# In-place box sums in the row3 and row3v buffers, with the freed SBUF moved to the spare region and its tail preloads

A Trainium2 kernel in raw Bass, reviewed for correctness before it was run.

## The reference

~~~python
import numpy as np
import jax
import jax.numpy as jnp
def _softmax(x, axis=-1):
    return jax.nn.softmax(x, axis=axis)
def _gelu(x):
    return jax.nn.gelu(x, approximate=True)
def _silu(x):
    return jax.nn.silu(x)
def _sigmoid(x):
    return jax.nn.sigmoid(x)
def _layernorm(x, axis=-1, eps=1e-5):
    m = jnp.mean(x, axis=axis, keepdims=True)
    v = jnp.var(x, axis=axis, keepdims=True)
    return (x - m) / jnp.sqrt(v + eps)
def _scatter_add(tgt, idx, src, axis=0):
    return tgt.at[idx].add(src)
def _segment_sum(src, seg, n):
    return jax.ops.segment_sum(src, seg, n)
kernel_name = 'mk_conv_seq_d1_conv_nchw256_3f3193'
def setup_inputs(seed: int = 0):
    np.random.seed(seed)
    _w = jnp.asarray
    def _rec_inputs():
        import jax
        import jax.numpy as jnp
        _gk = jax.random.key(seed)
        x = -0.0002023 + 1 * jax.random.normal(jax.random.fold_in(_gk, 1), (32, 256, 28, 28), jnp.float32)
        return x
    x = _rec_inputs()
    def _L0_conv_setup():
        import jax, jax.numpy as jnp
        import numpy as np
        KH = KW = 9
        PAD = KH // 2
        NUM_LEVELS = 2
        ANG_LEVELS = 6
        FACBASE = 2
        NBINS = NUM_LEVELS * ANG_LEVELS
        BH, BW = (4, 3)
        EPS = 1e-05
        DN = ('NCHW', 'OIHW', 'NCHW')
        def _logpolar_masks():
            masks = np.zeros((NBINS, 1, KH, KW), np.float32)
            cy, cx = (KH // 2, KW // 2)
            two_pi = 2.0 * np.pi
            for i in range(KH):
                for j in range(KW):
                    dy, dx = (i - cy, j - cx)
                    r = np.hypot(dy, dx)
                    if r < 1.0:
                        continue
                    lev = int(np.floor(np.log(r) / np.log(FACBASE)))
                    lev = min(max(lev, 0), NUM_LEVELS - 1)
                    th = np.arctan2(dy, dx) % two_pi
                    ang = min(int(th / (two_pi / ANG_LEVELS)), ANG_LEVELS - 1)
                    masks[lev * ANG_LEVELS + ang, 0, i, j] = 1.0
            cnt = masks.sum(axis=(1, 2, 3), keepdims=True)
            return masks / np.maximum(cnt, 1.0)
        _MASKS = _logpolar_masks()
        def log_pooling(x):
            B, C, H, W = x.shape
            k = jnp.asarray(_MASKS, dtype=x.dtype)
            y = jax.lax.conv_general_dilated(x.reshape(B * C, 1, H, W), k, (1, 1), [(PAD, PAD), (PAD, PAD)], dimension_numbers=DN)
            y = y.reshape(B, C, BH, BW, H, W)
            y = y.transpose(0, 1, 4, 2, 5, 3)
            return y.reshape(B, C, BH * H, BW * W)
        key = jax.random.key(seed)
        ks = jax.random.split(key, 4)
        B, C, H, W = (32, 256, 28, 28)
        return {'x': jax.random.normal(ks[0], (B, C, H, W), jnp.float32), 'w_conv1': jax.random.normal(ks[1], (C, C, BH, BW), jnp.float32) * 0.02, 'w_center': jax.random.normal(ks[2], (C, C, 1, 1), jnp.float32) * 0.05, 'b_center': jax.random.normal(ks[3], (C,), jnp.float32) * 0.01, 'gamma': jnp.ones((C,), jnp.float32), 'beta': jnp.zeros((C,), jnp.float32)}
    _L0_conv_all = _L0_conv_setup()
    _L0_conv_in = {k: v for k, v in _L0_conv_all.items() if k in ('w_conv1', 'w_center', 'b_center', 'gamma', 'beta', )}
    del _L0_conv_all
    return {
        "x": x,
        "L0_conv_w_conv1": _L0_conv_in["w_conv1"],
        "L0_conv_w_center": _L0_conv_in["w_center"],
        "L0_conv_b_center": _L0_conv_in["b_center"],
        "L0_conv_gamma": _L0_conv_in["gamma"],
        "L0_conv_beta": _L0_conv_in["beta"],
    }
def reference(x, L0_conv_w_conv1, L0_conv_w_center, L0_conv_b_center, L0_conv_gamma, L0_conv_beta):
    import jax
    import jax.numpy as jnp
    def _L0_conv_ref(x, w_conv1, w_center, b_center, gamma, beta):
        import jax, jax.numpy as jnp
        import numpy as np
        KH = KW = 9
        PAD = KH // 2
        NUM_LEVELS = 2
        ANG_LEVELS = 6
        FACBASE = 2
        NBINS = NUM_LEVELS * ANG_LEVELS
        BH, BW = (4, 3)
        EPS = 1e-05
        DN = ('NCHW', 'OIHW', 'NCHW')
        def _logpolar_masks():
            masks = np.zeros((NBINS, 1, KH, KW), np.float32)
            cy, cx = (KH // 2, KW // 2)
            two_pi = 2.0 * np.pi
            for i in range(KH):
                for j in range(KW):
                    dy, dx = (i - cy, j - cx)
                    r = np.hypot(dy, dx)
                    if r < 1.0:
                        continue
                    lev = int(np.floor(np.log(r) / np.log(FACBASE)))
                    lev = min(max(lev, 0), NUM_LEVELS - 1)
                    th = np.arctan2(dy, dx) % two_pi
                    ang = min(int(th / (two_pi / ANG_LEVELS)), ANG_LEVELS - 1)
                    masks[lev * ANG_LEVELS + ang, 0, i, j] = 1.0
            cnt = masks.sum(axis=(1, 2, 3), keepdims=True)
            return masks / np.maximum(cnt, 1.0)
        _MASKS = _logpolar_masks()
        def log_pooling(x):
            B, C, H, W = x.shape
            k = jnp.asarray(_MASKS, dtype=x.dtype)
            y = jax.lax.conv_general_dilated(x.reshape(B * C, 1, H, W), k, (1, 1), [(PAD, PAD), (PAD, PAD)], dimension_numbers=DN)
            y = y.reshape(B, C, BH, BW, H, W)
            y = y.transpose(0, 1, 4, 2, 5, 3)
            return y.reshape(B, C, BH * H, BW * W)
        xp = log_pooling(x)
        out = jax.lax.conv_general_dilated(xp, w_conv1, (BH, BW), 'VALID', dimension_numbers=DN)
        out = out + jax.lax.conv_general_dilated(x, w_center, (1, 1), 'VALID', dimension_numbers=DN)
        out = out + b_center[None, :, None, None]
        mean = out.mean(axis=(0, 2, 3), keepdims=True)
        var = out.var(axis=(0, 2, 3), keepdims=True)
        out = (out - mean) * jax.lax.rsqrt(var + EPS)
        out = out * gamma[None, :, None, None] + beta[None, :, None, None]
        return jax.nn.relu(out + x)
    def _gn(v, G=32, eps=1e-5):
        B_, C_, H_, W_ = v.shape
        g = v.reshape(B_, G, C_ // G, H_, W_)
        m = jnp.mean(g, axis=(2, 3, 4), keepdims=True)
        s = jnp.var(g, axis=(2, 3, 4), keepdims=True)
        return ((g - m) / jnp.sqrt(s + eps)).reshape(v.shape)
    def _ln_c(v, eps=1e-6):
        m = jnp.mean(v, axis=1, keepdims=True)
        s = jnp.var(v, axis=1, keepdims=True)
        return (v - m) / jnp.sqrt(s + eps)
    def _ln_t(v, eps=1e-5):
        m = jnp.mean(v, axis=-1, keepdims=True)
        s = jnp.var(v, axis=-1, keepdims=True)
        return (v - m) / jnp.sqrt(s + eps)
    def _to_tokens(v):
        B_, C_, H_, W_ = v.shape
        return v.reshape(B_, C_, H_ * W_).transpose(0, 2, 1)
    def _from_tokens(t, like):
        B_, C_, H_, W_ = like.shape
        return t.transpose(0, 2, 1).reshape(B_, C_, H_, W_)
    x = _L0_conv_ref(x, L0_conv_w_conv1, L0_conv_w_center, L0_conv_b_center, L0_conv_gamma, L0_conv_beta)
    return x
_drawn_inputs = setup_inputs
def setup_inputs(seed=0):
    import zlib
    import numpy as np
    out = dict(_drawn_inputs(seed))
    spreads = {'L0_conv_gamma': (1.0, 0.2), 'L0_conv_beta': (0.0, 0.1)}
    factors = {}
    for name, (base, spread) in spreads.items():
        noise = np.random.default_rng([zlib.crc32(name.encode()), seed]).standard_normal(out[name].shape)
        drawn = base * np.exp(spread * noise) if base else spread * noise
        out[name] = jnp.asarray(drawn.astype(out[name].dtype))
    for name, factor in factors.items():
        out[name] = (out[name] * factor).astype(out[name].dtype)
    return out
~~~

## The kernel before

This version passed the check below.

~~~python
from contextlib import ExitStack
import concourse.bass as bass
import numpy as np
from concourse import mybir
def conv_bn_relu_program(nc, x, x_wide, w_raw, b_center, gamma, beta, out, y_dram):
    F32 = mybir.dt.float32
    F32R = mybir.dt.float32r
    ALU = mybir.AluOpType
    ACT = mybir.ActivationFunctionType
    AXIS_X = mybir.AxisListType.X
    IMAGES, P, CH, W, H = x.shape
    EDGE, RIM = 2, 4
    TALL_PITCH = H + 2 * RIM
    CHANNELS = P * CH
    HW = H * W
    U = W // 2
    HALF = U * H
    EPS = 1e-5
    SHORTER = HALF - U
    TALL = H + 2
    RAW_A, RAW_C, RAW_D, RAW_F, RAW_MID, RAW_OUTER = 0, 1, 2, 3, 4, 7
    RAW = 13
    TAP_M1, TAP_M2, TAP_C, TAP_D, TAP_F, TAP_A, TAP_OUTER = 0, 3, 6, 7, 8, 9, 10
    TAPS = 16
    INNER_TAPS = TAP_OUTER
    GROUPS = [(TAP_M1, TAP_C, None, 0.25), (TAP_C, TAP_D, RAW_C, 1.0), (TAP_D, TAP_F, RAW_D, 0.5),
              (TAP_F, TAP_A, RAW_F, -1.0), (TAP_A, TAP_OUTER, RAW_A, -0.5),
              (TAP_OUTER, TAP_OUTER + 2, RAW_OUTER, 1.0 / 14),
              (TAP_OUTER + 2, TAPS, RAW_OUTER + 2, 1.0 / 11)]
    M_GROUP, INNER_GROUPS, FIRST_OUTER_GROUP = 1, 5, 6
    PAIRS = 3
    PAIR_PLACES = [[(1, 0), (0, 0)], [(1, 0), (0, 0)], [(0, 2), (0, 0)]]
    PAIR_SHAPE = [(U - 1, H), (U - 1, H), (U, H - 2)]
    HALF_PLANE = (U - 1) * H
    assert HALF_PLANE == U * (H - 2)
    PAIR = 4 * HALF_PLANE
    ROW3_H, ROW3V_H, BOX4_H, BOX3_H = H + 3, H + 5, H + 3, H + 4
    ROW2_H = ENDS_H = TALL_PITCH
    X_PAD = (W + 4) * H
    BANK = 512
    MBANK = 2 * CH
    ctx = ExitStack()
    with ctx:
        def sb(name, size, dt=F32):
            return ctx.enter_context(nc.sbuf_tensor(name, [P, size], dt))
        def sem(name):
            return ctx.enter_context(nc.semaphore(name))
        def view(buf, first, *dims):
            whole = buf[:, :]
            return bass.AP(whole.tensor, whole.offset + first, [list(whole.ap[0]), *map(list, dims)])
        start_of, end_of, used = {}, {}, [0]
        with ExitStack() as phase1:
            def reused(name, size, dt=F32):
                size = -(-size // 8) * 8
                start_of[name] = used[0]
                used[0] += size
                end_of[name] = used[0]
                return phase1.enter_context(nc.sbuf_tensor(name, [P, size], dt))
            w_stage = reused("w_stage", CH * RAW * CHANNELS)
            spare = reused("spare", 2 * PAIR + 4 * HALF)
            w_first = reused("w_first", 2 * TAPS * CHANNELS, F32R)
            row2 = reused("row2", (W + 3) * ROW2_H)
            row3 = reused("row3", (W + 2) * ROW3_H)
            row3v = reused("row3v", (W + 2) * ROW3V_H)
            box4 = reused("box4", (W + 2) * BOX4_H)
            box3 = reused("box3", (W + 2) * BOX3_H)
            ends = reused("ends", W * ENDS_H)
            d03 = reused("d03", 2 * U * TALL)
            INNER = 6 * HALF
            inner_split = reused("inner_split", 2 * INNER, F32R)
            w_inner = reused("w_inner", 2 * INNER_TAPS * CHANNELS, F32R)
            pooled_split = reused("pooled_split", PAIRS * 2 * PAIR, F32R)
            w_outer = reused("w_outer", 2 * (TAPS - INNER_TAPS) * CHANNELS, F32R)
        phase2 = sb("phase2", used[0])
        x_pad = sb("x_pad", CH * X_PAD)
        y_stage = sb("y_stage", CH * HW)
        m_copy = sb("m_copy", 2 * CH * HALF)
        D1, D2, VD, SD = 0, HALF, 2 * HALF, 4 * HALF
        INNER_LOW = start_of["inner_split"] + INNER
        POOLED_LOW = start_of["pooled_split"] + PAIR
        def w_part(c, lo, tap):
            if c == 0:
                return w_first, (lo * TAPS + tap) * CHANNELS
            if tap < INNER_TAPS:
                return w_inner, (lo * INNER_TAPS + tap) * CHANNELS
            return w_outer, (lo * (TAPS - INNER_TAPS) + tap - INNER_TAPS) * CHANNELS
        LAST = IMAGES - 1
        PLACE = CH * HW
        PLACES = used[0] // PLACE
        SLOTS = 1 + PLACES // 2
        assert IMAGES % SLOTS == 0
        ROUNDS = IMAGES // SLOTS
        def places_within(name):
            return end_of[name] // PLACE
        AFTER_STAGE = places_within("spare")
        AFTER_FIRST = places_within("w_first")
        AFTER_SUMS = places_within("d03")
        AFTER_INNER = places_within("w_inner")
        AFTER_PAIR = (start_of["pooled_split"] + 2 * 2 * PAIR) // PLACE
        ALL_PLACES = 2 * (SLOTS - 1)
        def tail_image(round_, d):
            return LAST if round_ == d == 0 else SLOTS * round_ + d - 1
        def y_slot(d):
            return y_stage[:, :] if d == 0 else view(phase2, 2 * (d - 1) * PLACE, (1, PLACE))
        def x_slot(d, o):
            if d == 0:
                return view(x_pad, o * X_PAD + 2 * H, (1, HW))
            return view(phase2, (2 * d - 1) * PLACE + o * HW, (1, HW))
        def x_slot_whole(d):
            if d == 0:
                return view(x_pad, 2 * H, (X_PAD, CH), (1, HW))
            return view(phase2, (2 * d - 1) * PLACE, (HW, CH), (1, HW))
        minus_pivot = sb("minus_pivot", CH)
        sums = sb("sums", 2 * CH * IMAGES)
        totals = sb("totals", 2 * CH)
        square = sb("square", CH)
        mean = sb("mean", CH)
        bias = sb("bias", CH)
        gam = sb("gam", CH)
        bet = sb("bet", CH)
        var = sb("var", CH)
        std = sb("std", CH)
        rstd = sb("rstd", CH)
        newton = sb("newton", CH)
        bn_scale = sb("bn_scale", CH)
        bn_shift = sb("bn_shift", CH)
        acc = ctx.enter_context(nc.psum_tensor("acc", [P, 8 * BANK], F32))
        params_loaded = sem("params_loaded")
        w_loaded = [[sem(f"w_loaded{c}{part}") for part in range(2)] for c in range(CH)]
        w_sums_ready = sem("w_sums_ready")
        w_moved = sem("w_moved")
        w_hi_ready = sem("w_hi_ready")
        w_lo_ready = sem("w_lo_ready")
        zeroed = sem("zeroed")
        warmed_up = sem("warmed_up")
        x_loaded = [sem(f"x_loaded{c}") for c in range(CH)]
        d_ready = sem("d_ready")
        v_ready = sem("v_ready")
        inner_hi_ready = sem("inner_hi_ready")
        inner_lo_ready = sem("inner_lo_ready")
        row2_begun = sem("row2_begun")
        row2_ready = sem("row2_ready")
        ends_begun = sem("ends_begun")
        sum_turns = sem("sum_turns")
        row3_ready = sem("row3_ready")
        row3v_ready = sem("row3v_ready")
        box4_ready = sem("box4_ready")
        box3_ready = sem("box3_ready")
        ends_ready = sem("ends_ready")
        pooled_ready = sem("pooled_ready")
        pooled_hi_ready = sem("pooled_hi_ready")
        pooled_lo_ready = sem("pooled_lo_ready")
        m_done = sem("m_done")
        inner_done = sem("inner_done")
        pooled_done = sem("pooled_done")
        m_copied = sem("m_copied")
        middle_taken = sem("middle_taken")
        y_ready = sem("y_ready")
        y_saved = sem("y_saved")
        pivot_ready = sem("pivot_ready")
        y_measured = sem("y_measured")
        bn_chain = sem("bn_chain")
        var_ready = sem("var_ready")
        std_ready = sem("std_ready")
        bn_ready = sem("bn_ready")
        tail_loaded = [sem(f"tail_loaded{d}") for d in range(SLOTS)]
        tail_x_loaded = [sem(f"tail_x_loaded{d}") for d in range(SLOTS)]
        scaled = sem("scaled")
        relu_done = sem("relu_done")
        stored = [sem(f"stored{d}") for d in range(SLOTS)]
        WARM_UP = 70
        KINDS = 2
        MOMENTS = KINDS * CH
        FREE = 1
        def wait_from_one(engine, semaphore, count):
            if isinstance(count, int) and count <= 0:
                return
            engine.wait_ge(semaphore, count)
        block = ctx.enter_context(nc.Block())
        ZEROED = 12
        @block.gpsimd
        def _(pool):
            n = 0
            for edge in (std[:, :], pooled_split[:, 0:HALF],
                         x_pad[:, 0:2 * H], x_pad[:, (W + 2) * H:X_PAD + 2 * H], x_pad[:, X_PAD + (W + 2) * H:],
                         view(d03, 0, (TALL, 2 * U), (TALL - 1, 2)),
                         view(row3, 0, (ROW3_H, W + 2)), view(row3, H + 1, (ROW3_H, W + 2), (1, 2)),
                         view(row3v, 0, (ROW3V_H, W + 2), (1, 2)), view(row3v, H + 3, (ROW3V_H, W + 2), (1, 2)),
                         view(box3, 0, (BOX3_H, W + 2)), view(box3, H + 3, (BOX3_H, W + 2))):
                if edge.dtype == F32R:
                    edge = edge.bitcast(F32)
                nc.gpsimd.memset(edge, 0.0).then_inc(zeroed, 1)
                n += 1
            assert n == ZEROED
            def add_from(image, c, buf, first_column, n_columns):
                return pool.dma_start(view(buf, 0, (1, n_columns * TALL_PITCH)),
                                      x_wide[bass.ds(image, 1), :, c, bass.ds(
                                          (first_column + EDGE) * TALL_PITCH, n_columns * TALL_PITCH)]
                                      .rearrange("n p f -> p (n f)"), accum_op=ALU.add)
            def wait_first(semaphore, count):
                pool.wait_ge(semaphore, count)
                nc.gpsimd.sem_inc(sum_turns, 1)
            def image_sums(image):
                for c in range(CH):
                    s = CH * image + c
                    wait_first(row2_begun, 16 * (s + 1))
                    add_from(image, c, row2, -1, W + 3).then_inc(row2_ready, 16)
                    wait_first(ends_begun, 16 * (s + 1))
                    add_from(image, c, ends, 2, W).then_inc(ends_ready, 16)
            image_sums(0)
            with pool.Fori(1, IMAGES) as image:
                image_sums(image)
            for round_ in range(1, ROUNDS):
                for d in range(SLOTS):
                    pool.wait_ge(stored[d], 16 * round_)
                    pool.dma_start(x_slot_whole(d), x[tail_image(round_, d)].rearrange("p c w h -> p c (w h)"))\
                        .then_inc(tail_x_loaded[d], 16)
        @block.sync
        def _(sp):
            def load_x(image, c):
                sp.dma_start(view(x_pad, c * X_PAD + 2 * H, (1, HW)),
                             x[bass.ds(image, 1), :, c].rearrange("n p w h -> p (n w h)"))\
                    .then_inc(x_loaded[c], 16)
            def begin_sum(image, c, buf, n_columns, begun):
                sp.dma_start(view(buf, 0, (1, n_columns * TALL_PITCH)),
                             x_wide[bass.ds(image, 1), :, c, 0:n_columns * TALL_PITCH]
                             .rearrange("n p f -> p (n f)")).then_inc(begun, 16)
            def begin_sums(image, c):
                s = CH * image + c
                wait_from_one(sp, pooled_ready, PAIRS * s - 1)
                begin_sum(image, c, row2, W + 3, row2_begun)
                wait_from_one(sp, pooled_ready, PAIRS * s)
                begin_sum(image, c, ends, W, ends_begun)
            def load_weights(c, part):
                first, end = ((0, RAW_OUTER), (RAW_OUTER, RAW))[part]
                sp.dma_start(view(w_stage, (c * RAW + first) * CHANNELS, (1, (end - first) * CHANNELS)),
                             w_raw[:, c, first:end, :].rearrange("p k o -> p (k o)"))\
                    .then_inc(w_loaded[c][part], 16)
            def image_steps(image, first=False, last=False):
                for c in range(CH):
                    if not last:
                        sp.wait_ge(row3_ready, CH * image + c + 1)
                        sp.wait_ge(v_ready, CH * image + c + 1)
                        load_x(image + 1, c)
                    if c == 0:
                        begin_sums(image, 1)
                    elif not last:
                        begin_sums(image + 1, 0)
                    if c == 0 and not first:
                        sp.wait_ge(y_ready, CH * image + FREE)
                        sp.dma_start(y_dram[bass.ds(image - 1, 1)].rearrange("n p f -> p (n f)"),
                                     y_stage[:, :]).then_inc(y_saved, 16)
            def load_tail_y(round_, d):
                sp.dma_start(y_slot(d), y_dram[tail_image(round_, d)]).then_inc(tail_loaded[d], 16)
            def load_tail_x(round_, d):
                sp.dma_start(x_slot_whole(d), x[tail_image(round_, d)].rearrange("p c w h -> p c (w h)"))\
                    .then_inc(tail_loaded[d], 16)
            def load_places(first, end):
                for k in range(first, min(end, ALL_PLACES)):
                    (load_tail_x if k % 2 else load_tail_y)(0, 1 + k // 2)
            load_x(0, 0)
            load_weights(0, 0)
            begin_sum(0, 0, row2, W + 3, row2_begun)
            begin_sum(0, 0, ends, W, ends_begun)
            sp.wait_ge(row2_ready, 16)
            load_weights(0, 1)
            load_x(0, 1)
            load_weights(1, 0)
            load_weights(1, 1)
            for dst, src in ((bias, b_center), (gam, gamma), (bet, beta)):
                sp.dma_start(dst[:, :], src).then_inc(params_loaded, 16)
            image_steps(0, first=True)
            with sp.Fori(1, LAST - 2) as image:
                image_steps(image)
            image_steps(LAST - 2)
            sp.wait_ge(w_lo_ready, CH * len(GROUPS))
            sp.wait_ge(y_saved, 16 * (LAST - 3))
            load_places(0, 1)
            image_steps(LAST - 1)
            load_places(1, 3)
            image_steps(LAST, last=True)
            sp.wait_ge(y_saved, 16 * LAST)
            load_places(3, AFTER_STAGE)
            sp.wait_ge(pooled_done, PAIRS * (CH * IMAGES - 1))
            load_places(AFTER_STAGE, AFTER_FIRST)
            sp.wait_ge(pooled_lo_ready, PAIRS * CH * IMAGES)
            load_places(AFTER_FIRST, AFTER_SUMS)
            sp.wait_ge(inner_done, CH * IMAGES)
            load_places(AFTER_SUMS, AFTER_INNER)
            sp.wait_ge(pooled_done, PAIRS * CH * IMAGES - 1)
            load_places(AFTER_INNER, AFTER_PAIR)
            sp.wait_ge(pooled_done, PAIRS * CH * IMAGES)
            load_places(AFTER_PAIR, ALL_PLACES)
            for round_ in range(1, ROUNDS):
                for d in range(SLOTS):
                    sp.wait_ge(stored[d], 16 * round_)
                    load_tail_y(round_, d)
            for d in range(SLOTS):
                sp.wait_ge(stored[d], 16 * ROUNDS)
        @block.scalar
        def _(act):
            def split_weights(c, groups):
                for g in groups:
                    a, b, raw, factor = GROUPS[g]
                    if raw is None:
                        act.wait_ge(w_sums_ready, c + 1)
                        source = view(y_stage, 0, (1, (b - a) * CHANNELS))
                    else:
                        act.wait_ge(w_loaded[c][raw >= RAW_OUTER], 16)
                        source = view(w_stage, (c * RAW + raw) * CHANNELS, (1, (b - a) * CHANNELS))
                    dst, at = w_part(c, 0, a)
                    nc.scalar.activation(view(dst, at, (1, (b - a) * CHANNELS)), source, ACT.Copy,
                                         scale=factor).then_inc(w_hi_ready, 1)
            def split_inner(s):
                act.wait_ge(v_ready, s + 1)
                nc.scalar.activation(view(inner_split, 0, (1, SD)), view(phase2, INNER_LOW, (1, SD)), ACT.Copy)\
                    .then_inc(inner_hi_ready, 1)
                nc.scalar.activation(view(inner_split, SD, (HALF, 2), (H, U), (1, H)),
                                     view(d03, 2, (U * TALL - 2, 2), (TALL, U), (1, H)), ACT.Copy)\
                    .then_inc(inner_hi_ready, 1)
            def split_pooled(s, j):
                act.wait_ge(pooled_ready, PAIRS * s + j + 1)
                nc.scalar.activation(view(pooled_split, 2 * j * PAIR, (1, PAIR)),
                                     view(phase2, POOLED_LOW + 2 * j * PAIR, (1, PAIR)), ACT.Copy)\
                    .then_inc(pooled_hi_ready, 1)
            def copy_middle(image):
                act.wait_ge(m_done, image + 1)
                wait_from_one(act, y_measured, MOMENTS * image)
                wait_from_one(act, middle_taken, image + FREE)
                for m in range(2):
                    nc.scalar.activation(view(m_copy, m * CH * HALF, (HALF, CH), (H, U), (1, H)),
                                         view(acc, (MBANK + CH * m) * BANK, (BANK, CH), (1, U), (U, H)), ACT.Copy)\
                        .then_inc(m_copied, 1)
            def make_pivot():
                for o in range(CH):
                    act.wait_ge(y_ready, o + 1 + FREE)
                    wait_from_one(act, pivot_ready, o)
                    nc.scalar.activation(view(m_copy, 0, (1, HW)), view(y_stage, o * HW, (1, HW)), ACT.Identity,
                                         scale=-1.0 / HW, accum_out=minus_pivot[:, o:o + 1])\
                        .then_inc(pivot_ready, 1)
            def measure(image, o):
                act.wait_ge(y_ready, CH * image + o + 1 + FREE)
                act.wait_ge(pivot_ready, CH)
                for kind, function in enumerate((ACT.Identity, ACT.Square)):
                    wait_from_one(act, y_measured, MOMENTS * image + KINDS * o + kind)
                    nc.scalar.activation(view(m_copy, 0, (1, HW)), view(y_stage, o * HW, (1, HW)), function,
                                         bias=minus_pivot[:, o:o + 1],
                                         accum_out=sums[:, bass.ds((kind * CH + o) * IMAGES + image, 1)])\
                        .then_inc(y_measured, 1)
            def image_steps(image, first=False, second=False):
                for c in range(CH):
                    s = CH * image + c
                    if c == 0 and not first:
                        copy_middle(image - 1)
                    split_inner(s)
                    if c == 1 and not first:
                        measure(image - 1, 1)
                    if first:
                        split_weights(c, range(len(GROUPS)))
                        act.wait_ge(warmed_up, 1)
                    for j in range(PAIRS):
                        split_pooled(s, j)
                    if second and c == 0:
                        make_pivot()
                    if c == 0 and not first:
                        measure(image - 1, 0)
            act.sem_inc(m_copied, FREE)
            act.wait_ge(zeroed, 1)
            nc.scalar.activation(std[:, :], std[:, :], ACT.Sqrt)
            act.wait_ge(zeroed, ZEROED)
            image_steps(0, first=True)
            image_steps(1, second=True)
            with act.Fori(2, IMAGES) as image:
                image_steps(image)
            copy_middle(LAST)
            for o in range(CH):
                measure(LAST, o)
            act.wait_ge(var_ready, 1)
            nc.scalar.activation(std[:, :], var[:, :], ACT.Sqrt).then_inc(std_ready, 1)
            act.wait_ge(bn_ready, 1)
            for round_ in range(ROUNDS):
                for d in range(SLOTS):
                    turn = round_ * SLOTS + d
                    for o in range(CH):
                        act.wait_ge(scaled, CH * turn + o + 1)
                        nc.scalar.activation(x_slot(d, o), x_slot(d, o), ACT.Relu,
                                             bias=bn_shift[:, o:o + 1]).then_inc(relu_done, 1)
                    act.wait_ge(relu_done, CH * (turn + 1))
                    act.dma_start(out[tail_image(round_, d)].rearrange("p c w h -> p c (w h)"),
                                  x_slot_whole(d)).then_inc(stored[d], 16)
        @block.vector
        def _(dve):
            add = lambda out_, a, b: nc.vector.tensor_tensor(out_, a, b, ALU.add)
            sub = lambda out_, a, b: nc.vector.tensor_tensor(out_, a, b, ALU.subtract)
            chain = [0]
            def link(ins):
                chain[0] += 1
                ins.then_inc(bn_chain, 1)
                dve.wait_ge(bn_chain, chain[0])
            def transform_weights(c):
                def raw(k, n=1):
                    return view(w_stage, (c * RAW + k) * CHANNELS, (1, n * CHANNELS))
                def side(k, n=1):
                    return view(y_stage, (3 + k) * CHANNELS, (1, n * CHANNELS))
                dve.wait_ge(w_loaded[c][0], 16)
                wait_from_one(dve, w_lo_ready, len(GROUPS) * c)
                nc.vector.scalar_tensor_tensor(out=side(0), in0=raw(RAW_F), scalar=2.0, in1=raw(RAW_D),
                                               op0=ALU.mult, op1=ALU.add)
                add(side(1), raw(RAW_A), raw(RAW_D))
                nc.vector.scalar_tensor_tensor(out=side(2), in0=raw(RAW_C), scalar=2.0, in1=raw(RAW_A),
                                               op0=ALU.mult, op1=ALU.add).then_inc(w_moved, 1)
                dve.wait_ge(w_moved, 2 * c + 1)
                nc.vector.scalar_tensor_tensor(out=view(y_stage, 0, (1, 3 * CHANNELS)), in0=raw(RAW_MID, 3),
                                               scalar=2.0, in1=side(0, 3), op0=ALU.mult, op1=ALU.add)\
                    .then_inc(w_moved, 1)
                dve.wait_ge(w_moved, 2 * c + 2)
                nc.vector.scalar_tensor_tensor(out=side(0, 3), in0=raw(RAW_MID, 3), scalar=-2.0,
                                               in1=side(0, 3), op0=ALU.mult, op1=ALU.add)\
                    .then_inc(w_sums_ready, 1)
            def lo_of_weights(c, groups):
                for g in groups:
                    a, b, raw, factor = GROUPS[g]
                    dve.wait_ge(w_hi_ready, c * len(GROUPS) + g + 1)
                    if raw is None:
                        source = view(y_stage, 0, (1, (b - a) * CHANNELS))
                    else:
                        source = view(w_stage, (c * RAW + raw) * CHANNELS, (1, (b - a) * CHANNELS))
                    hi, hi_at = w_part(c, 0, a)
                    lo, lo_at = w_part(c, 1, a)
                    nc.vector.scalar_tensor_tensor(
                        out=view(lo, lo_at, (1, (b - a) * CHANNELS)), in0=source, scalar=factor,
                        in1=view(hi, hi_at, (1, (b - a) * CHANNELS)).bitcast(F32),
                        op0=ALU.mult, op1=ALU.subtract).then_inc(w_lo_ready, 1)
            every_other_column = (2 * H, U), (1, H)
            def take_middle(image):
                dve.wait_ge(m_copied, 2 * image + 2 + FREE)
                wait_from_one(dve, y_saved, 16 * image)
                wait_from_one(dve, y_measured, MOMENTS * image)
                m1, m2 = (view(m_copy, m * CH * HALF, (HALF, CH), (H, U), (1, H)) for m in range(2))
                add(view(y_stage, 0, (HW, CH), *every_other_column), m2, m1)
                sub(view(y_stage, H, (HW, CH), *every_other_column), m1, m2).then_inc(middle_taken, 1)
            def take_y(image):
                dve.wait_ge(pooled_done, PAIRS * CH * (image + 1))
                dve.wait_ge(middle_taken, image + 1 + FREE)
                for o in range(CH):
                    y = view(y_stage, o * HW, (H, 2), (2 * H, U), (1, H))
                    add(y, view(acc, 2 * o * BANK, (BANK, 2), (H, U), (1, H)), y).then_inc(y_ready, 1)
            def pooled_place(s, j, first, *dims):
                wait_from_one(dve, pooled_done, PAIRS * s - PAIRS + j + 1)
                return view(phase2, POOLED_LOW + 2 * j * PAIR + first, *dims)
            def pooled_sums(s, j, box, box_at, box_between, box_h, other, other_at, other_between, other_h):
                u, h = PAIR_SHAPE[j]
                add(pooled_place(s, j, 0, (PAIR // 2, 2), (h, 2 * u), (1, h)),
                    view(box, box_at, (box_between, 2), (box_h, 2 * u), (1, h)),
                    view(other, other_at, (other_between, 2), (other_h, 2 * u), (1, h))).then_inc(pooled_ready, 1)
            def short_sum(s, m):
                u, h = PAIR_SHAPE[2]
                return add(pooled_place(s, 2, m * PAIR // 2, (HALF_PLANE, 2), (h, u), (1, h)),
                           view(box3, BOX3_H + 1 + 4 * m, (BOX3_H, 2), (2 * BOX3_H, u), (1, h)),
                           view(ends, RIM - 2 + 6 * m, (ENDS_H, 2), (2 * ENDS_H, u), (1, h)))
            def lo_of_pooled(s, j):
                dve.wait_ge(pooled_hi_ready, PAIRS * s + j + 1)
                sub(view(pooled_split, (2 * j + 1) * PAIR, (1, PAIR)),
                    view(phase2, POOLED_LOW + 2 * j * PAIR, (1, PAIR)),
                    view(pooled_split, 2 * j * PAIR, (1, PAIR)).bitcast(F32))\
                    .then_inc(pooled_lo_ready, 1)
            def columns(c, first_column, step, n, *more):
                return view(x_pad, c * X_PAD + (first_column + 2) * H, *more, (step * H, n), (1, H))
            def differences(image, c):
                s = CH * image + c
                dve.wait_ge(x_loaded[c], 16 * (image + 1))
                wait_from_one(dve, inner_lo_ready, 2 * s)
                sub(view(d03, 1, (U * TALL, 2), (TALL, U), (1, H)),
                    columns(c, -1, 2, U, (H, 2)), columns(c, 1, 2, U, (H, 2))).then_inc(d_ready, 1)
                even, odd = (view(x_pad, c * X_PAD + (q + 2) * H, *every_other_column) for q in range(2))
                wait_from_one(dve, inner_done, s)
                add(view(phase2, INNER_LOW + D1, (1, U), (U, H)), even, odd)
                sub(view(phase2, INNER_LOW + D2, (1, U), (U, H)), odd, even)
                dve.wait_ge(d_ready, s + 1)
                add(view(phase2, INNER_LOW + VD, (HALF, 2), (H, U), (1, H)),
                    view(d03, 0, (U * TALL + 1, 2), (TALL, U), (1, H)),
                    view(d03, 1, (U * TALL + 1, 2), (TALL, U), (1, H))).then_inc(v_ready, 1)
            def lo_of_sums(s):
                dve.wait_ge(inner_hi_ready, 2 * s + 1)
                sub(view(inner_split, INNER, (1, SD)), view(phase2, INNER_LOW, (1, SD)),
                    view(inner_split, 0, (1, SD)).bitcast(F32)).then_inc(inner_lo_ready, 1)
            def lo_of_shifted(s):
                dve.wait_ge(inner_hi_ready, 2 * s + 2)
                sub(view(inner_split, INNER + SD, (HALF, 2), (H, U), (1, H)),
                    view(d03, 2, (U * TALL - 2, 2), (TALL, U), (1, H)),
                    view(inner_split, SD, (HALF, 2), (H, U), (1, H)).bitcast(F32)).then_inc(inner_lo_ready, 1)
            def three_columns(image, c):
                s = CH * image + c
                dve.wait_ge(x_loaded[c], 16 * (image + 1))
                dve.wait_ge(row2_ready, 16 * (s + 1))
                add(view(row3, 1, (ROW3_H, W + 2), (1, H)), view(row2, 4, (ROW2_H, W + 2), (1, H)),
                    columns(c, 0, 1, W + 2)).then_inc(row3_ready, 1)
                dve.wait_ge(row3_ready, s + 1)
                add(view(row3v, 2, (ROW3V_H, W + 2), (1, H + 1)), view(row3, 0, (ROW3_H, W + 2), (1, H + 1)),
                    view(row3, 1, (ROW3_H, W + 2), (1, H + 1))).then_inc(row3v_ready, 1)
            def boxes(s):
                dve.wait_ge(row3v_ready, s + 1)
                add(view(box4, 0, (BOX4_H, W + 2), (1, H + 3)), view(row3v, 0, (ROW3V_H, W + 2), (1, H + 3)),
                    view(row3v, 2, (ROW3V_H, W + 2), (1, H + 3))).then_inc(box4_ready, 1)
                add(view(box3, 1, (BOX3_H, W + 2), (1, H + 2)), view(row3v, 1, (ROW3V_H, W + 2), (1, H + 2)),
                    view(row3, 1, (ROW3_H, W + 2), (1, H + 2))).then_inc(box3_ready, 1)
            def first_sum(s):
                dve.wait_ge(box4_ready, s + 1)
                pooled_sums(s, 0, box4, 0, 4 * BOX4_H + 3, BOX4_H, row2, 0, 5 * ROW2_H + 8, ROW2_H)
            def second_sum(s):
                dve.wait_ge(box3_ready, s + 1)
                pooled_sums(s, 1, box3, 4, 4 * BOX3_H - 4, BOX3_H, row2, 8, 5 * ROW2_H - 8, ROW2_H)
            def third_sum(s):
                dve.wait_ge(ends_ready, 16 * (s + 1))
                short_sum(s, 0)
                short_sum(s, 1).then_inc(pooled_ready, 1)
            def first_image():
                for c in range(CH):
                    differences(0, c)
                    transform_weights(c)
                    lo_of_sums(c)
                    lo_of_weights(c, range(INNER_GROUPS))
                    lo_of_shifted(c)
                    three_columns(0, c)
                    boxes(c)
                    first_sum(c)
                    second_sum(c)
                    lo_of_weights(c, [FIRST_OUTER_GROUP - 1])
                    lo_of_pooled(c, 0)
                    third_sum(c)
                    lo_of_weights(c, range(FIRST_OUTER_GROUP, len(GROUPS)))
                    lo_of_pooled(c, 1)
                    lo_of_pooled(c, 2)
            def image_steps(image, second=False):
                for c in range(CH):
                    s = CH * image + c
                    differences(image, c)
                    if c == 0:
                        take_middle(image - 1)
                        lo_of_sums(s)
                        three_columns(image, c)
                    else:
                        three_columns(image, c)
                        lo_of_sums(s)
                    lo_of_shifted(s)
                    if second and c == 0:
                        take_y(image - 1)
                    boxes(s)
                    if not second and c == 0:
                        take_y(image - 1)
                    first_sum(s)
                    second_sum(s)
                    lo_of_pooled(s, 0)
                    third_sum(s)
                    lo_of_pooled(s, 1)
                    lo_of_pooled(s, 2)
            dve.sem_inc(y_ready, FREE)
            dve.sem_inc(middle_taken, FREE)
            dve.wait_ge(zeroed, ZEROED)
            first_image()
            image_steps(1, second=True)
            with dve.Fori(2, IMAGES) as image:
                image_steps(image)
            take_middle(LAST)
            take_y(LAST)
            dve.wait_ge(y_measured, MOMENTS * IMAGES)
            link(nc.vector.reduce_sum(totals[:, :], view(sums, 0, (IMAGES, 2 * CH), (1, IMAGES)), AXIS_X))
            link(nc.vector.tensor_scalar(totals[:, :], totals[:, :], 1.0 / (IMAGES * HW), None, ALU.mult))
            link(nc.vector.tensor_tensor(square[:, :], totals[:, 0:CH], totals[:, 0:CH], ALU.mult))
            link(sub(var[:, :], totals[:, CH:2 * CH], square[:, :]))
            nc.vector.tensor_scalar(var[:, :], var[:, :], 0.0, EPS, ALU.max, ALU.add).then_inc(var_ready, 1)
            dve.wait_ge(params_loaded, 48)
            dve.wait_ge(pivot_ready, CH)
            link(sub(mean[:, :], totals[:, 0:CH], minus_pivot[:, :]))
            link(add(mean[:, :], mean[:, :], bias[:, :]))
            link(sub(bn_shift[:, :], bias[:, :], mean[:, :]))
            dve.wait_ge(std_ready, 1)
            link(nc.vector.reciprocal(rstd[:, :], std[:, :]))
            link(nc.vector.tensor_tensor(newton[:, :], rstd[:, :], rstd[:, :], ALU.mult))
            link(nc.vector.tensor_tensor(newton[:, :], newton[:, :], var[:, :], ALU.mult))
            link(nc.vector.tensor_scalar(newton[:, :], newton[:, :], -0.5, 1.5, ALU.mult, ALU.add))
            link(nc.vector.tensor_tensor(rstd[:, :], rstd[:, :], newton[:, :], ALU.mult))
            link(nc.vector.tensor_tensor(bn_scale[:, :], rstd[:, :], gam[:, :], ALU.mult))
            link(nc.vector.tensor_tensor(bn_shift[:, :], bn_shift[:, :], bn_scale[:, :], ALU.mult))
            add(bn_shift[:, :], bn_shift[:, :], bet[:, :]).then_inc(bn_ready, 1)
            for round_ in range(ROUNDS):
                for d in range(SLOTS):
                    wait_from_one(dve, tail_loaded[d], 16 * round_ + 32 * (d > 0))
                    wait_from_one(dve, tail_x_loaded[d], 16 * round_)
                    for o in range(CH):
                        nc.vector.scalar_tensor_tensor(
                            out=x_slot(d, o), in0=y_slot(d)[:, o * HW:(o + 1) * HW],
                            scalar=bn_scale[:, o:o + 1], in1=x_slot(d, o), op0=ALU.mult, op1=ALU.add)\
                            .then_inc(scaled, 1)
        @block.tensor
        def _(pe):
            def products(c, o, tap, place, buf, hi, lo, *dims, start=False, stop=False):
                hi_w, hi_at = w_part(c, 0, tap)
                lo_w, lo_at = w_part(c, 1, tap)
                hi_w, lo_w = (view(w, at + o * P, (1, P)) for w, at in ((hi_w, hi_at), (lo_w, lo_at)))
                hi_in, lo_in = view(buf, hi, *dims), view(buf, lo, *dims)
                nc.tensor.matmul(place, hi_w, hi_in, start=start, stop=False)
                nc.tensor.matmul(place, lo_w, hi_in, start=False, stop=False)
                return nc.tensor.matmul(place, hi_w, lo_in, start=False, stop=stop)
            pe.wait_ge(zeroed, 2)
            zeros = pooled_split[:, 0:HALF]
            for k in range(WARM_UP):
                warm = nc.tensor.matmul(view(acc, 7 * BANK, (1, HALF)), zeros[:, 0:P], zeros,
                                        start=True, stop=True)
            warm.then_inc(warmed_up, 1)
            with pe.Fori(0, IMAGES) as image:
                for c in range(CH):
                    s = CH * image + c
                    pe.wait_ge(w_lo_ready, c * len(GROUPS) + M_GROUP)
                    pe.wait_ge(inner_lo_ready, 2 * s + 1)
                    if c == 0:
                        pe.wait_ge(m_copied, 2 * image + FREE)
                    for m, (tap, data) in enumerate(((TAP_M1, D1), (TAP_M2, D2))):
                        for o in range(CH):
                            bank = (MBANK + CH * m + o) * BANK
                            products(c, o, tap + 1, view(acc, bank, (1, HALF)),
                                     inner_split, data, INNER + data, (1, HALF), start=c == 0)
                            products(c, o, tap, view(acc, bank + U, (1, SHORTER)),
                                     inner_split, data, INNER + data, (1, SHORTER))
                            last = products(c, o, tap + 2, view(acc, bank, (1, SHORTER)),
                                            inner_split, data + U, INNER + data + U, (1, SHORTER), stop=c == CH - 1)
                    if c == CH - 1:
                        last.then_inc(m_done, 1)
                    pe.wait_ge(w_lo_ready, c * len(GROUPS) + INNER_GROUPS)
                    pe.wait_ge(inner_lo_ready, 2 * s + 2)
                    for o in range(CH):
                        if c == 0:
                            pe.wait_ge(y_ready, CH * image + FREE)
                        for q, (with_v, with_d) in enumerate(((TAP_D, TAP_C), (TAP_A, TAP_F))):
                            place = view(acc, (2 * o + q) * BANK, (1, HALF))
                            at = VD + q * HALF
                            products(c, o, with_v, place, inner_split, at, INNER + at, (1, HALF), start=c == 0)
                            at = SD + q * HALF
                            last = products(c, o, with_d, place, inner_split, at, INNER + at, (1, HALF))
                    last.then_inc(inner_done, 1)
                    for j in range(PAIRS):
                        pe.wait_ge(w_lo_ready, c * len(GROUPS) + min(FIRST_OUTER_GROUP + j, len(GROUPS)))
                        pe.wait_ge(pooled_lo_ready, PAIRS * s + j + 1)
                        u, h = PAIR_SHAPE[j]
                        for m, (u0, h0) in enumerate(PAIR_PLACES[j]):
                            for o in range(CH):
                                for q in range(2):
                                    place = view(acc, (2 * o + q) * BANK + u0 * H + h0, (H, u), (1, h))
                                    between, step = (HALF_PLANE, h) if j == 2 else (h, 2 * h)
                                    at = 2 * j * PAIR + m * PAIR // 2 + q * between
                                    last = products(c, o, TAP_OUTER + 2 * j + m, place, pooled_split, at, at + PAIR,
                                                    (step, u), (1, h), stop=c == CH - 1 and j == PAIRS - 1 and m == 1)
                        last.then_inc(pooled_done, 1)
def kernel(x, L0_conv_w_conv1, L0_conv_w_center, L0_conv_b_center, L0_conv_gamma, L0_conv_beta):
    import numpy as np
    import concourse.bacc as bacc
    from concourse import mybir
    from concourse.bass_utils import run_bass_kernel_spmd
    images, channels, height, width = x.shape
    halves = channels // 128
    w = np.asarray(L0_conv_w_conv1).reshape(channels, channels, -1).transpose(1, 2, 0)
    center = np.asarray(L0_conv_w_center).reshape(channels, channels).T[:, None, :]
    w = np.concatenate([w, center], axis=1)
    order = [0, 2, 3, 5, 4, w.shape[1] - 1, 1, 9, 6, 8, 11, 10, 7]
    by_half = np.arange(channels).reshape(128, halves).T.reshape(-1)
    w_raw = np.ascontiguousarray(w[:, order][:, :, by_half].reshape(128, halves, len(order), channels))
    def per_partition(v):
        return np.ascontiguousarray(np.asarray(v).reshape(128, -1))
    x_cols = np.ascontiguousarray(
        np.asarray(x).reshape(images, 128, halves, height, width).transpose(0, 1, 2, 4, 3))
    x_wide = np.pad(x_cols, ((0, 0), (0, 0), (0, 0), (2, 2), (4, 4))).reshape(images, 128, halves, -1)
    arrays = {
        "x": x_cols,
        "x_wide": x_wide,
        "w_raw": w_raw,
        "b_center": per_partition(L0_conv_b_center),
        "gamma": per_partition(L0_conv_gamma),
        "beta": per_partition(L0_conv_beta),
    }
    nc = bacc.Bacc("TRN2", target_bir_lowering=False, num_devices=1)
    f32 = mybir.dt.float32
    args = [nc.dram_tensor(name, a.shape, f32, kind="ExternalInput").ap() for name, a in arrays.items()]
    out = nc.dram_tensor("out", (images, 128, halves, width, height), f32, kind="ExternalOutput").ap()
    y_dram = nc.dram_tensor("y_dram", (images, 128, halves * height * width), f32, kind="Internal").ap()
    conv_bn_relu_program(nc, *args, out, y_dram)
    result = run_bass_kernel_spmd(nc, [arrays], core_ids=[0])
    got = np.asarray(result.results[0]["out"]).reshape(images, 128, halves, width, height)
    return np.ascontiguousarray(got.transpose(0, 1, 2, 4, 3)).reshape(images, channels, height, width)
~~~

## The change

The change drops the separate `box4` and `box3` buffers and builds both box sums in place: the three-row box inside `row3`, the four-row box inside `row3v`. Two small Vector memsets per half image restore the zero borders that the in-place sums overwrite. The space saved goes to `spare`, which sits beside `w_stage`, so more BatchNorm-tail tiles can be loaded before the convolution ends. One tail load also moves ahead of the last image.

~~~diff
--- before.py
+++ after.py
@@ -33,9 +33,9 @@
     PAIR_SHAPE = [(U - 1, H), (U - 1, H), (U, H - 2)]
     HALF_PLANE = (U - 1) * H
     assert HALF_PLANE == U * (H - 2)
     PAIR = 4 * HALF_PLANE
-    ROW3_H, ROW3V_H, BOX4_H, BOX3_H = H + 3, H + 5, H + 3, H + 4
+    ROW3_H, ROW3V_H = H + 4, H + 5
     ROW2_H = ENDS_H = TALL_PITCH
     X_PAD = (W + 4) * H
     BANK = 512
     MBANK = 2 * CH
@@ -56,15 +56,13 @@
                 used[0] += size
                 end_of[name] = used[0]
                 return phase1.enter_context(nc.sbuf_tensor(name, [P, size], dt))
             w_stage = reused("w_stage", CH * RAW * CHANNELS)
-            spare = reused("spare", 2 * PAIR + 4 * HALF)
+            spare = reused("spare", 2 * PAIR + 4 * HALF + (W + 2) * (2 * H + 6))
             w_first = reused("w_first", 2 * TAPS * CHANNELS, F32R)
             row2 = reused("row2", (W + 3) * ROW2_H)
             row3 = reused("row3", (W + 2) * ROW3_H)
             row3v = reused("row3v", (W + 2) * ROW3V_H)
-            box4 = reused("box4", (W + 2) * BOX4_H)
-            box3 = reused("box3", (W + 2) * BOX3_H)
             ends = reused("ends", W * ENDS_H)
             d03 = reused("d03", 2 * U * TALL)
             INNER = 6 * HALF
             inner_split = reused("inner_split", 2 * INNER, F32R)
@@ -176,18 +174,17 @@
             if isinstance(count, int) and count <= 0:
                 return
             engine.wait_ge(semaphore, count)
         block = ctx.enter_context(nc.Block())
-        ZEROED = 12
+        ZEROED = 10
         @block.gpsimd
         def _(pool):
             n = 0
             for edge in (std[:, :], pooled_split[:, 0:HALF],
                          x_pad[:, 0:2 * H], x_pad[:, (W + 2) * H:X_PAD + 2 * H], x_pad[:, X_PAD + (W + 2) * H:],
                          view(d03, 0, (TALL, 2 * U), (TALL - 1, 2)),
-                         view(row3, 0, (ROW3_H, W + 2)), view(row3, H + 1, (ROW3_H, W + 2), (1, 2)),
-                         view(row3v, 0, (ROW3V_H, W + 2), (1, 2)), view(row3v, H + 3, (ROW3V_H, W + 2), (1, 2)),
-                         view(box3, 0, (BOX3_H, W + 2)), view(box3, H + 3, (BOX3_H, W + 2))):
+                         view(row3, 0, (ROW3_H, W + 2)), view(row3, H + 1, (ROW3_H, W + 2), (1, 3)),
+                         view(row3v, 0, (ROW3V_H, W + 2), (1, 2)), view(row3v, H + 3, (ROW3V_H, W + 2), (1, 2))):
                 if edge.dtype == F32R:
                     edge = edge.bitcast(F32)
                 nc.gpsimd.memset(edge, 0.0).then_inc(zeroed, 1)
                 n += 1
@@ -276,12 +273,12 @@
             sp.wait_ge(w_lo_ready, CH * len(GROUPS))
             sp.wait_ge(y_saved, 16 * (LAST - 3))
             load_places(0, 1)
             image_steps(LAST - 1)
-            load_places(1, 3)
+            load_places(1, 4)
             image_steps(LAST, last=True)
             sp.wait_ge(y_saved, 16 * LAST)
-            load_places(3, AFTER_STAGE)
+            load_places(4, AFTER_STAGE)
             sp.wait_ge(pooled_done, PAIRS * (CH * IMAGES - 1))
             load_places(AFTER_STAGE, AFTER_FIRST)
             sp.wait_ge(pooled_lo_ready, PAIRS * CH * IMAGES)
             load_places(AFTER_FIRST, AFTER_SUMS)
@@ -455,9 +452,9 @@
                     view(other, other_at, (other_between, 2), (other_h, 2 * u), (1, h))).then_inc(pooled_ready, 1)
             def short_sum(s, m):
                 u, h = PAIR_SHAPE[2]
                 return add(pooled_place(s, 2, m * PAIR // 2, (HALF_PLANE, 2), (h, u), (1, h)),
-                           view(box3, BOX3_H + 1 + 4 * m, (BOX3_H, 2), (2 * BOX3_H, u), (1, h)),
+                           view(row3, ROW3_H + 1 + 4 * m, (ROW3_H, 2), (2 * ROW3_H, u), (1, h)),
                            view(ends, RIM - 2 + 6 * m, (ENDS_H, 2), (2 * ENDS_H, u), (1, h)))
             def lo_of_pooled(s, j):
                 dve.wait_ge(pooled_hi_ready, PAIRS * s + j + 1)
                 sub(view(pooled_split, (2 * j + 1) * PAIR, (1, PAIR)),
@@ -492,25 +489,27 @@
             def three_columns(image, c):
                 s = CH * image + c
                 dve.wait_ge(x_loaded[c], 16 * (image + 1))
                 dve.wait_ge(row2_ready, 16 * (s + 1))
+                nc.vector.memset(view(row3, H + 1, (ROW3_H, W + 2), (1, 2)), 0.0)
+                nc.vector.memset(view(row3v, 0, (ROW3V_H, W + 2), (1, 2)), 0.0)
                 add(view(row3, 1, (ROW3_H, W + 2), (1, H)), view(row2, 4, (ROW2_H, W + 2), (1, H)),
                     columns(c, 0, 1, W + 2)).then_inc(row3_ready, 1)
                 dve.wait_ge(row3_ready, s + 1)
                 add(view(row3v, 2, (ROW3V_H, W + 2), (1, H + 1)), view(row3, 0, (ROW3_H, W + 2), (1, H + 1)),
                     view(row3, 1, (ROW3_H, W + 2), (1, H + 1))).then_inc(row3v_ready, 1)
             def boxes(s):
                 dve.wait_ge(row3v_ready, s + 1)
-                add(view(box4, 0, (BOX4_H, W + 2), (1, H + 3)), view(row3v, 0, (ROW3V_H, W + 2), (1, H + 3)),
+                three = view(row3, 1, (ROW3_H, W + 2), (1, H + 2))
+                add(three, view(row3v, 1, (ROW3V_H, W + 2), (1, H + 2)), three).then_inc(box3_ready, 1)
+                add(view(row3v, 0, (ROW3V_H, W + 2), (1, H + 3)), view(row3v, 0, (ROW3V_H, W + 2), (1, H + 3)),
                     view(row3v, 2, (ROW3V_H, W + 2), (1, H + 3))).then_inc(box4_ready, 1)
-                add(view(box3, 1, (BOX3_H, W + 2), (1, H + 2)), view(row3v, 1, (ROW3V_H, W + 2), (1, H + 2)),
-                    view(row3, 1, (ROW3_H, W + 2), (1, H + 2))).then_inc(box3_ready, 1)
             def first_sum(s):
                 dve.wait_ge(box4_ready, s + 1)
-                pooled_sums(s, 0, box4, 0, 4 * BOX4_H + 3, BOX4_H, row2, 0, 5 * ROW2_H + 8, ROW2_H)
+                pooled_sums(s, 0, row3v, 0, 4 * ROW3V_H + 3, ROW3V_H, row2, 0, 5 * ROW2_H + 8, ROW2_H)
             def second_sum(s):
                 dve.wait_ge(box3_ready, s + 1)
-                pooled_sums(s, 1, box3, 4, 4 * BOX3_H - 4, BOX3_H, row2, 8, 5 * ROW2_H - 8, ROW2_H)
+                pooled_sums(s, 1, row3, 4, 4 * ROW3_H - 4, ROW3_H, row2, 8, 5 * ROW2_H - 8, ROW2_H)
             def third_sum(s):
                 dve.wait_ge(ends_ready, 16 * (s + 1))
                 short_sum(s, 0)
                 short_sum(s, 1).then_inc(pooled_ready, 1)
~~~

## The check

The check is the build for the chip, then a run in the instruction-level simulator with its race detector on. The run must end, and the outputs must be finite and agree with the reference within bounds. The ways it can end:

A. it passes
B. a data race: two accesses to the same memory (SBUF, PSUM or DRAM) that nothing orders, a PSUM bank conflict among them
C. a semaphore race: a wait that different increments can meet, or an increment or clear that is not ordered with a wait and can change what the wait sees
D. deadlock or hang: instructions wait on each other for ever, whether the build finds the cycle, the simulator stops, or the run times out
E. NaN or inf turns up in an output or on the way
F. wrong values: finite, but they differ from the reference by more than the check allows
G. a read of memory that was never written or still holds another tile's data, or an access out of bounds
H. the build refuses the kernel: no space, an operand or instruction that the hardware rules do not allow, or a check of the builder such as low-precision accumulation
I. the chip stops the program with an error

## The review, before the run

Sizes used: H=W=28, U=14, `PLACE`=1568, `ROW3_H`=32, `ROW3V_H`=33.

**In-place sums in `boxes` (least trusted).** There are now two DVE instructions back to back:
- `add(three, view(row3v, 1, ...), three).then_inc(box3_ready, 1)` reads row3v[1..30] of every column.
- `add(view(row3v, 0, ...), view(row3v, 0, ...), view(row3v, 2, ...))` writes row3v[0..30].

That is a write after read on the same bytes. The only wait in `boxes` is `dve.wait_ge(row3v_ready, s + 1)`, which comes before both. `box3_ready` is not waited on until `second_sum`, after the overwrite has been issued. Before the change the outputs were separate buffers, so the pair had no conflict.

Only DVE issue order separates them now. The rest of the kernel does not rely on that:
- `transform_weights` puts `dve.wait_ge(w_moved, 2 * c + 2)` between a read of `side(0, 3)` and its overwrite, a pure same-engine write after read.
- `measure` waits on its own `y_measured` before rewriting scratch in `m_copy`.

No unwaited same-engine SBUF conflict was found elsewhere in the version that passed. The values would be right in order. The open question is whether the detector accepts program order for a read followed by a write. `dve.wait_ge(box3_ready, s + 1)` between the two adds would close it.

**Overlap inside the second add.** Element i reads i and i+2 and writes i, so an ascending pass is right. The 33-word pitch keeps columns apart. The Trainium skill's VectorE page gives `tensor_tensor` no two-port mode, so the half-split order does not arise. A builder refusal of the partial overlap is unlikely.

**Borders.**
- row3: [0] and [31] are never overwritten after the Pool memset, now `(1, 3)` from H+1. [29,30] are re-zeroed each trip, and [1..28] are rewritten.
- row3v: [0,1] are re-zeroed, [2..30] rewritten, and [31,32] stay zero.
- No unwritten word is read. `ZEROED` = 10 matches ten list entries.

**Memset ordering.** Neither memset has an increment, but each precedes an add that increments `row3_ready` or `row3v_ready`, which is waited on before use. `short_sum(s, 0)` already relies on a later increment in the same way. Earlier readers of row3 and row3v finish before `lo_of_pooled(s, 2)` passes: ACT raises that `pooled_hi_ready` only after `pooled_ready` reaches 3s+3. Safe.

**Writing `three` over row3.** The row3v add that reads row3 is covered by the `row3v_ready` wait. Safe.

**Indices.**
- `first_sum` uses `4 * ROW3V_H + 3`: columns 0..25 and 4..29, rows 0..27 and 3..30.
- `second_sum` keeps pitch 32: rows 4..31 and 0..27.
- `short_sum` reads rows 1..26 and 5..30.
- All match the old boxes.

**Space and aliasing.** `spare` rounds to 6344 and `used` is 47744, against 47752 before, so it still fits. `PLACES` = 30, `SLOTS` = 16, `ROUNDS` = 2. Sizes stay multiples of 8, and the aliases through `start_of` follow.

**Tail preloads.**
- Place 3 ends at 6272, inside the 6656-word `w_stage`, which is free after the `w_lo_ready` wait. It loads x, so it needs no `y_saved`.
- `AFTER_STAGE` = 8 ends at 12544, below the `spare` end at 13000.
- `AFTER_FIRST` = 13 ends at 20384, below 21192.
- `AFTER_SUMS` = 16 ends at 25088, below 26112.
- `AFTER_INNER` = 22 and `AFTER_PAIR` = 26 also stay under their ends.
- Each preloaded slot still receives two increments of 16 before the wait for 32.

**Semaphores and deadlock.** `box3_ready` and `box4_ready` each rise once per half image. Swapping their order blocks no waiter. Cross-engine counts other than `ZEROED` are unchanged.

**Numerics.** The additions and their operands are the same as before.

Chances: A 43%, B 48%, C 1%, D 1%, E 1%, F 2%, G 1%, H 2%, I 1%.

Forecast: B

## The result

The version failed with a data race.

~~~text
RaceCondition: Single-core race (core 0)
WRITE(row3v) without proper synchronization with prior op READ(row3v) which is DVE instruction #21, but this WRITE is only synchronized with DVE instructions through #20.
Prior Instruction I-815 : DVE TensorTensor wait:S[row3v_ready]>=1 out=[dt.float32@row3_set+1:[[960, 128], [32, 30], [1, 30]]] in=[dt.float32@row3v_set+1:[[992, 128], [33, 30], [1, 30]], dt.float32@row3_set+1:[[960, 128], [32, 30], [1, 30]]] op=AluOpType.add  update:S[box3_ready]++1
Current Instruction I-816 : DVE TensorTensor out=[dt.float32@row3v_set:[[992, 128], [33, 30], [1, 31]]] in=[dt.float32@row3v_set:[[992, 128], [33, 30], [1, 31]], dt.float32@row3v_set+2:[[992, 128], [33, 30], [1, 31]]] op=AluOpType.add  update:S[box4_ready]++1
~~~

## The repair

A later version passed the same check. Against the failing version:

~~~diff
--- before.py
+++ after.py
@@ -501,6 +501,7 @@
                 dve.wait_ge(row3v_ready, s + 1)
                 three = view(row3, 1, (ROW3_H, W + 2), (1, H + 2))
                 add(three, view(row3v, 1, (ROW3V_H, W + 2), (1, H + 2)), three).then_inc(box3_ready, 1)
+                dve.wait_ge(box3_ready, s + 1)
                 add(view(row3v, 0, (ROW3V_H, W + 2), (1, H + 3)), view(row3v, 0, (ROW3V_H, W + 2), (1, H + 3)),
                     view(row3v, 2, (ROW3V_H, W + 2), (1, H + 3))).then_inc(box4_ready, 1)
             def first_sum(s):
~~~

## Why

The fault is in `boxes`, where the change builds both sums in place:

- The first add is `add(three, view(row3v, 1, (ROW3V_H, W + 2), (1, H + 2)), three).then_inc(box3_ready, 1)`. It reads row3v words 1 to 30 of each of the 30 columns.
- The second add has `view(row3v, 0, (ROW3V_H, W + 2), (1, H + 3))` as its output. It writes row3v words 0 to 30 of the same columns.

The write therefore covers every `row3v` word that the first add reads. The only wait in the function, `dve.wait_ge(row3v_ready, s + 1)`, comes before both adds. Nothing waits on `box3_ready` until `second_sum`, after the overwrite has been issued.

Before the change, both adds read `row3v` without writing it, and wrote to `box4` and `box3`, so the pair had no conflict. Removing those buffers turned a shared read into a write after a read.

The numbers in the message can be counted from the code. On Vector, `first_image` with c = 0 issues these engine instructions:

- four in `differences` (1 to 4);
- five in `transform_weights` (5 to 9);
- one in `lo_of_sums` (10);
- five in `lo_of_weights(c, range(INNER_GROUPS))` (11 to 15);
- one in `lo_of_shifted` (16);
- two memsets and two adds in `three_columns` (17 to 20);
- the two adds in `boxes` (21 and 22).

Instruction 20 is the `row3v` add that increments `row3v_ready`. The wait on that semaphore is why the write is "only synchronized with DVE instructions through #20". Instruction 21 is the add that reads row3v. The printed `wait:S[row3v_ready]>=1` gives s = 0, so the report comes on the first half of the first image. The same pair recurs on every later half image.

The repair is one line between the adds: `dve.wait_ge(box3_ready, s + 1)`. The first add raises `box3_ready` once per half image, so the count is s + 1 exactly when the add of this half image has completed. Vector then issues the overwrite only after the read has finished. This supplies the missing ordering on every trip, since the count follows s. It does not hide the pair from the checker.

The wait cannot deadlock, because the add that satisfies it comes earlier in the same queue. The `box3_ready` wait in `second_sum` is now redundant.

Swapping the adds would not be a cure. The four-row sum would then overwrite the words that the three-row sum still needs.

The repaired version keeps everything else in the change and passes:

- the added Vector memsets and the reduced `ZEROED`;
- the larger `spare` and the earlier `load_places(1, 4)`;
- the new pitches;
- the overlap of input and output inside each add.

None of these failed the check. The failing run stopped at the race, so it does not show whether its values would have been right.

## On a chip

Nothing shown settles harm on a chip. The Trainium skill page "VectorE: DVE Perf Modes" measures stale data when a Vector instruction reads what the one before it wrote with no semaphore between, but it gives no measurement for a write after a read. Vector's queue is in order and the second add reads the inputs of each element before writing that element, so damage looks less likely here; that is reasoning and was not run.

## The review in hindsight

The review named the exact pair, the direction of the conflict, the one wait that precedes both adds, and the line that the repair later added. The deciding step was to compare the adds with the kernel's own practice: `dve.wait_ge(w_moved, 2 * c + 2)` in `transform_weights` separates a read of `side(0, 3)` from its overwrite on the same engine.

It left open "whether the detector accepts program order for a read followed by a write", and so put A at 43% against B at 48%. The `w_moved` wait was some evidence against that, since it has no other conflict to order, though its presence in a version that passed does not show that the detector needs it. The `measure` example is weaker support, because rewriting `m_copy` is a write after a write.

The other areas it closed, such as borders, pitches, aliasing and tail loads, are unchanged in the version that passed.

## What to carry to other kernels

When separate output buffers are replaced by in-place results, list every earlier reader of the buffer that is now overwritten, including readers on the same engine. In this check, program order on one engine did not order a write after a read; a wait on the reader's own completion semaphore did. An increment orders nothing until something waits on it before the conflicting access, so check where the wait stands and not only that the semaphore exists.
